# A change to a kernel

A Trainium2 kernel in Tile. Each change is traced through the code before it is run; then its result is given, and at the end why.

## The reference

~~~python
import numpy as np
import jax
import jax.numpy as jnp
def _softmax(x, axis=-1):
    return jax.nn.softmax(x, axis=axis)
def _gelu(x):
    return jax.nn.gelu(x, approximate=True)
def _silu(x):
    return jax.nn.silu(x)
def _sigmoid(x):
    return jax.nn.sigmoid(x)
def _layernorm(x, axis=-1, eps=1e-05):
    m = jnp.mean(x, axis=axis, keepdims=True)
    v = jnp.var(x, axis=axis, keepdims=True)
    return (x - m) / jnp.sqrt(v + eps)
def _scatter_add(tgt, idx, src, axis=0):
    return tgt.at[idx].add(src)
def _segment_sum(src, seg, n):
    return jax.ops.segment_sum(src, seg, n)
kernel_name = 'mk_recurrent_d1_jaxref_r8_1856e0'
def setup_inputs(seed: int=0):
    np.random.seed(seed)
    _w = jnp.asarray
    def _L0_attn_setup():
        import math
        import jax, jax.numpy as jnp
        import numpy as np
        N_HEADS = 32
        ALIBI_BIAS_MAX = 8
        def _alibi_slopes(n_heads, alibi_bias_max=8):
            _n = 2 ** math.ceil(math.log2(n_heads))
            m = jnp.arange(1, _n + 1, dtype=jnp.float32) * (alibi_bias_max / _n)
            slopes = 1.0 / jnp.power(2.0, m)
            if _n != n_heads:
                slopes = jnp.concatenate([slopes[1::2], slopes[::2]])[:n_heads]
            return slopes
        key = jax.random.key(seed)
        k1, k2, k3 = jax.random.split(key, 3)
        B, S, D = (1, 256, 512)
        x = jax.random.normal(k1, (B, S, D), dtype=jnp.float32)
        w_qkv = jax.random.normal(k2, (3 * D, D), dtype=jnp.float32) * 0.02
        b_qkv = jnp.zeros((3 * D,), dtype=jnp.float32)
        w_out = jax.random.normal(k3, (D, D), dtype=jnp.float32) * 0.02
        b_out = jnp.zeros((D,), dtype=jnp.float32)
        return {'x': x, 'w_qkv': w_qkv, 'b_qkv': b_qkv, 'w_out': w_out, 'b_out': b_out}
    _L0_attn_in = _L0_attn_setup()
    def _L0_ffn_setup():
        import jax, jax.numpy as jnp
        import numpy as np
        _TRIPLES = [(1, 2, 3), (1, 4, 5), (1, 7, 6), (2, 4, 6), (2, 5, 7), (3, 4, 7), (3, 6, 5)]
        def _oct_struct():
            S = np.zeros((8, 8, 8), np.float32)
            S[0, 0, 0] = 1.0
            for i in range(1, 8):
                S[0, i, i] = 1.0
                S[i, 0, i] = 1.0
                S[i, i, 0] = -1.0
            for a, b, c in _TRIPLES:
                for x, y, z in ((a, b, c), (b, c, a), (c, a, b)):
                    S[x, y, z] = 1.0
                    S[y, x, z] = -1.0
            return jnp.asarray(S)
        S_OCT = _oct_struct()
        N_EMBD = 512
        HIDDEN = 1366
        def ternary_dequant(W):
            scale = jnp.mean(jnp.abs(W))
            Wq = scale * jnp.clip(jnp.round(W / scale), -1.0, 1.0)
            return W + jax.lax.stop_gradient(Wq - W)
        def oct_ternary_linear(xp, W):
            Wq = ternary_dequant(W)
            M = jnp.einsum('jik,jod->koid', S_OCT, Wq)
            return jnp.einsum('...id,koid->...ko', xp, M)
        key = jax.random.key(seed)
        k1, k2, k3, k4 = jax.random.split(key, 4)
        B, T = (2, 256)
        d8, h8 = (N_EMBD // 8, HIDDEN // 8)
        std_in = 1.0 / np.sqrt(N_EMBD)
        std_h = 1.0 / np.sqrt(HIDDEN)
        return {'x': jax.random.normal(k1, (B, T, N_EMBD), jnp.float32), 'w_gate': jax.random.normal(k2, (8, h8, d8), jnp.float32) * std_in, 'w_up': jax.random.normal(k3, (8, h8, d8), jnp.float32) * std_in, 'w_down': jax.random.normal(k4, (8, d8, h8), jnp.float32) * std_h}
    _L0_ffn_in = _L0_ffn_setup()
    _d = {'L0_attn_x': _L0_attn_in['x'], 'L0_attn_w_qkv': _L0_attn_in['w_qkv'], 'L0_attn_b_qkv': _L0_attn_in['b_qkv'], 'L0_attn_w_out': _L0_attn_in['w_out'], 'L0_attn_b_out': _L0_attn_in['b_out'], 'L0_ffn_w_gate': _L0_ffn_in['w_gate'], 'L0_ffn_w_up': _L0_ffn_in['w_up'], 'L0_ffn_w_down': _L0_ffn_in['w_down']}
    _x0 = _d['L0_attn_x']
    _d['L0_attn_x'] = jax.random.normal(jax.random.fold_in(jax.random.key(seed), 1), (2, 1024, 512), dtype=_x0.dtype)
    del _x0
    return _d
def reference(L0_attn_x, L0_attn_w_qkv, L0_attn_b_qkv, L0_attn_w_out, L0_attn_b_out, L0_ffn_w_gate, L0_ffn_w_up, L0_ffn_w_down):
    def _L0_attn_ref(x, w_qkv, b_qkv, w_out, b_out):
        import math
        import jax, jax.numpy as jnp
        import numpy as np
        N_HEADS = 32
        ALIBI_BIAS_MAX = 8
        def _alibi_slopes(n_heads, alibi_bias_max=8):
            _n = 2 ** math.ceil(math.log2(n_heads))
            m = jnp.arange(1, _n + 1, dtype=jnp.float32) * (alibi_bias_max / _n)
            slopes = 1.0 / jnp.power(2.0, m)
            if _n != n_heads:
                slopes = jnp.concatenate([slopes[1::2], slopes[::2]])[:n_heads]
            return slopes
        B, S, D = x.shape
        H = N_HEADS
        hd = D // H
        qkv = jnp.einsum('bsd,od->bso', x, w_qkv) + b_qkv
        q, k, v = jnp.split(qkv, 3, axis=-1)
        q = q.reshape(B, S, H, hd)
        k = k.reshape(B, S, H, hd)
        v = v.reshape(B, S, H, hd)
        scale = 1.0 / math.sqrt(hd)
        scores = jnp.einsum('bqhd,bkhd->bhqk', q, k) * scale
        slopes = _alibi_slopes(H, ALIBI_BIAS_MAX)
        positions = jnp.arange(1 - S, 1, dtype=jnp.float32)
        alibi = slopes[:, None] * positions[None, :]
        scores = scores + alibi[None, :, None, :]
        causal = jnp.arange(S)[:, None] >= jnp.arange(S)[None, :]
        scores = jnp.where(causal[None, None, :, :], scores, jnp.float32(-1000000000.0))
        attn = jax.nn.softmax(scores, axis=-1)
        out = jnp.einsum('bhqk,bkhd->bqhd', attn, v).reshape(B, S, D)
        return jnp.einsum('bsd,od->bso', out, w_out) + b_out
    def _L0_ffn_ref(x, w_gate, w_up, w_down):
        import jax, jax.numpy as jnp
        import numpy as np
        _TRIPLES = [(1, 2, 3), (1, 4, 5), (1, 7, 6), (2, 4, 6), (2, 5, 7), (3, 4, 7), (3, 6, 5)]
        def _oct_struct():
            S = np.zeros((8, 8, 8), np.float32)
            S[0, 0, 0] = 1.0
            for i in range(1, 8):
                S[0, i, i] = 1.0
                S[i, 0, i] = 1.0
                S[i, i, 0] = -1.0
            for a, b, c in _TRIPLES:
                for x, y, z in ((a, b, c), (b, c, a), (c, a, b)):
                    S[x, y, z] = 1.0
                    S[y, x, z] = -1.0
            return jnp.asarray(S)
        S_OCT = _oct_struct()
        N_EMBD = 512
        HIDDEN = 1366
        def ternary_dequant(W):
            scale = jnp.mean(jnp.abs(W))
            Wq = scale * jnp.clip(jnp.round(W / scale), -1.0, 1.0)
            return W + jax.lax.stop_gradient(Wq - W)
        def oct_ternary_linear(xp, W):
            Wq = ternary_dequant(W)
            M = jnp.einsum('jik,jod->koid', S_OCT, Wq)
            return jnp.einsum('...id,koid->...ko', xp, M)
        B, T, D = x.shape
        xp = x.reshape(B, T, 8, D // 8)
        gate = oct_ternary_linear(xp, w_gate).reshape(B, T, -1)
        up = oct_ternary_linear(xp, w_up).reshape(B, T, -1)
        h = jax.nn.silu(gate) * up
        hp = h.reshape(B, T, 8, h.shape[-1] // 8)
        out = oct_ternary_linear(hp, w_down).reshape(B, T, D)
        return out
    x = L0_attn_x
    xn = _layernorm(x, axis=-1)
    s = _L0_attn_ref(xn, L0_attn_w_qkv, L0_attn_b_qkv, L0_attn_w_out, L0_attn_b_out)
    g = _silu(_L0_ffn_ref(xn, L0_ffn_w_gate, L0_ffn_w_up, L0_ffn_w_down))
    x = x + s * g
    return x
_drawn_inputs = setup_inputs
def setup_inputs(seed=0):
    import zlib
    import numpy as np
    out = dict(_drawn_inputs(seed))
    spreads = {'L0_attn_b_qkv': (0.0, 0.8), 'L0_attn_b_out': (0.0, 0.8)}
    factors = {'L0_attn_w_qkv': 8.0,
     'L0_attn_w_out': 8.0,
     'L0_ffn_w_gate': 5.778,
     'L0_ffn_w_up': 5.581,
     'L0_ffn_w_down': 5.571}
    for name, (base, spread) in spreads.items():
        noise = np.random.default_rng([zlib.crc32(name.encode()), seed]).standard_normal(out[name].shape)
        drawn = base * np.exp(spread * noise) if base else spread * noise
        out[name] = jnp.asarray(drawn.astype(out[name].dtype))
    for name, factor in factors.items():
        out[name] = (out[name] * factor).astype(out[name].dtype)
    return out
~~~

## The kernel

This version passes the check below. Parts that the changes do not touch are left out, as marked.

~~~python
from contextlib import ExitStack
import numpy as np
import concourse.bass as bass
import concourse.tile as tile
from concourse import mybir
from concourse.masks import make_identity
from concourse._compat import with_exitstack
F32 = mybir.dt.float32
F32R = mybir.dt.float32r
BF16 = mybir.dt.bfloat16
AF = mybir.ActivationFunctionType
ALU = mybir.AluOpType
AX = mybir.AxisListType
PSUM = bass.MemoryType.PSUM
DRAM = bass.MemoryType.DRAM
P = 128
B, S, D = 2, 1024, 512
NT = B * S
H, HD = 32, 16
NG = H // 4
KD = D // P
C8, H8 = D // 8, 170
HID = 8 * H8
NM = (HID + P - 1) // P
EPS = 1e-5
# ... lines 26 to 29 left out
def octonion_terms():
# ... lines 31 to 40 left out
    for (j, i, k), sign in s.items():
        assert (i, k) not in terms
        terms[i, k] = (j, sign)
# ... lines 44 to 49 stand in the diff
    tc: tile.TileContext,
    x: bass.AP,
    wqk: bass.AP,
    wv: bass.AP,
    wo: bass.AP,
    bqk: bass.AP,
    bv: bass.AP,
    bo: bass.AP,
    wg: bass.AP,
    wu: bass.AP,
    wd: bass.AP,
    cmask: bass.AP,
    calibi: bass.AP,
    conehot: bass.AP,
    csel: bass.AP,
# ... lines 65 to 70 stand in the diff
    VC = HD + 1
    TT = NT // P
    const = ctx.enter_context(tc.tile_pool(name="const", bufs=1))
    dram = ctx.enter_context(tc.tile_pool(name="dram", bufs=1, space=DRAM))
    spill = ctx.enter_context(tc.tile_pool(name="spill", bufs=2, space=DRAM))
    aw = ctx.enter_context(tc.tile_pool(name="aw", bufs=1))
# ... lines 77 to 81 left out
    wk = ctx.enter_context(tc.tile_pool(name="wk", bufs=2))
    ps_e = ctx.enter_context(tc.tile_pool(name="ps_e", bufs=3, space=PSUM))
    ps_x = ctx.enter_context(tc.tile_pool(name="ps_x", bufs=2, space=PSUM))
    ps_o = ctx.enter_context(tc.tile_pool(name="ps_o", bufs=1, space=PSUM))
    ps_m = ctx.enter_context(tc.tile_pool(name="ps_m", bufs=2, space=PSUM))
# ... lines 87 to 95 stand in the diff
    al_dram = dram.tile([2, H, S], F32, name="al_dram")
    signs_dram = dram.tile([2, 64, HID], F32, name="signs_dram")
    mw = dram.tile([NM, P, 4, P], F32, name="mw")
    wq_raw, wq_tiles = {}, {}
    def load_wq(gp, eng):
        t = wqp.tile([P, 2, KD, 2, 4, 32], F32, tag="wqr", name=f"wqr_{gp[0]}_{gp[1]}")
        for n in range(2):
            pe(
                eng.dma_start(
                    out=t[:, n].rearrange("p k w h e -> p (k w h e)"), in_=wqk[2 * gp[1] + n]
                )
            )
        wq_raw[gp] = t
    def compact_wq(gp):
        t = wq_raw.pop(gp)
# ... lines 111 to 117 stand in the diff
        wq_tiles[gp] = w
    q_ring, k_ring = [], []
# ... lines 120 to 137 stand in the diff
        wv_tiles[n] = w
    bqk_sb = aw.tile([P, 2, NP], F32, name="bqk_sb")
    bv_sb = aw.tile([P, D], F32, name="bv_sb")
    mask = aw.tile([P, 512], F32, name="mask")
    bo_sb = aw.tile([P, D], F32, name="bo_sb")
    scale = {n: aw.tile([P, 3], F32, name=f"sc_{n}") for n in "gud"}
    early = ctx.enter_context(tc.tile_pool(name="early", bufs=1))
    wop = ctx.enter_context(tc.tile_pool(name="wop", bufs=1))
    wo_sb = []
    x_tiles = {}
    def load_x(t, eng):
        tag = ("ot", "ot", "oT", "oT", "y", "y", "posb", "scr")[t if t < 8 else 2 + t % 4]
        xt = wk.tile([P, D], F32, tag=tag, name=f"xt_{t}", bufs=1 if t in (6, 7) else 2)
# ... lines 151 to 173 stand in the diff
    def measure(t, n):
        if t % n == 0:
# ... lines 176 to 197 stand in the diff
    ident16 = aw.tile([P, P], BF16, name="ident16")
# ... lines 199 to 206 stand in the diff
            compare_op=ALU.is_ge,
            fill=-BIG,
            base=0,
            channel_multiplier=-1,
        )
    assert all(j == i ^ k for (i, k), (j, _) in TERMS.items())
# ... lines 213 to 224 stand in the diff
        w = home.tile([P, 8, H8], F32, tag=tag, name=f"w_{name}")
        pe(eng.dma_start(out=w[0:64].rearrange("p j o -> p (j o)"), in_=src))
        pairs = src.rearrange("p (j s o) -> p j s o", s=2, o=H8)
        swapped = w[64:128].rearrange("p (j s) o -> p j s o", s=2)
        for n in range(2):
            pe(eng.dma_start(out=swapped[:, :, n, :], in_=pairs[:, :, 1 - n, :]))
        w_tiles[name] = w
# ... lines 232 to 238 stand in the diff
        part = w_tiles.pop((name, "sum"))
# ... lines 240 to 256 stand in the diff
    def expand_down(kp, half):
# ... lines 258 to 264 stand in the diff
                scale=sgn["d"][:, kp, k : k + 1],
            )
    def turn_down(kp, first):
        m = nat[kp].rearrange("p k o -> p (k o)")
        last = min(first + 4, NM)
        pt = ps_m.tile([P, 4, P], F32, tag="m", name=f"ptd_{kp}_{first}")
        for mt in range(first, last):
            fs = min(P, HID - mt * P)
# ... lines 273 to 303 stand in the diff
        return k_ring[(2 * (b * NG + g) + half) % 5]
# ... lines 305 to 311 stand in the diff
            if (b, hh) not in v_tiles:
                begin_v(b, hh)
            if c == 0:
                box[kt] = ps_m.tile([P, 512], F32, tag="m", name=f"pv_{b}_{hh}_{kt}")
            ps = box[kt]
            pe(
                nc.tensor.matmul(
                    ps[:, 0:256],
                    lhsT=xnT[:, c, b * S + kt * P : b * S + (kt + 1) * P],
                    rhs=wv_tiles[2 * b + hh][:, c, :],
# ... lines 322 to 324 left out
            )
# ... lines 326 to 332 stand in the diff
                    ps[:, 0:256].rearrange("p (h d) -> p h d", d=HD),
                    bv_sb[:, hh * 256 : (hh + 1) * 256].rearrange("p (h d) -> p h d", d=HD),
                    ALU.add,
# ... lines 336 to 341 left out
    def qk_items(b, gp):
        box = {}
        def product(which, c, kt):
# ... lines 345 to 351 left out
            if kt == 0:
                box["ps"] = ps_m.tile([P, 512], F32, tag="m", name=f"pqk_{b}_{gp}_{which}_{c}")
            ps = box["ps"]
            pe(
                nc.tensor.matmul(
                    ps,
                    lhsT=wq_tiles[b, gp][:, kt, which, :],
                    rhs=xnT[:, kt, b * S + c * 512 : b * S + (c + 1) * 512],
                    start=(kt == 0),
                    stop=(kt == KD - 1),
                )
# ... lines 363 to 378 stand in the diff
                in_=st.bitcast(F32),
            )
        return [
            (858, lambda w=w, c=c, kt=kt: product(w, c, kt), "qk" if kt == KD - 1 else None)
# ... lines 383 to 386 left out
    def heads(t, l, g, first, n):
        lo = (g % 2) * 64
        return t[l, lo : lo + 64, first : first + n].rearrange("(h d) n -> d h n", d=HD)
# ... lines 390 to 407 stand in the diff
    def max_items(b, g, qc):
        tiles = {}
        def begin():
            for name in ("left", "mx")[1 - qc :]:
                tiles[name] = wk.tile([P, 4, 4], F32, tag=name, name=f"{name}_{b}_{g}_{qc}")
        def products(tl, first, count, c, n):
            ps = ps_x.tile([P, 512], F32, tag="x", name=f"s1_{b}_{g}_{4 * qc + tl}_{c}_{first}")
            for j in range(count):
                pe(
                    nc.tensor.matmul(
                        ps[:, j * n : (j + 1) * n],
                        lhsT=q_of(b, g, qc)[0 : NR - 2, first + j, tl * P : (tl + 1) * P],
# ... lines 420 to 424 left out
            return ps[:, 0 : count * n].rearrange("p (h n) -> p h n", n=n)
        def left(tl, i):
# ... lines 427 to 446 stand in the diff
        for tl in range(4):
            if qc:
                for i in range(4):
                    items.append((1, 512, False, lambda tl=tl, i=i: left(tl, i)))
            count = (4, 2, 1, 1)[tl]
            for i in range(0, 4, count):
                items.append(
                    (
                        count,
                        (tl + 1) * P,
                        True,
                        lambda tl=tl, i=i, count=count: diagonal(tl, i, count),
                    )
                )
        return items, tiles
# ... lines 462 to 472 stand in the diff
        for tl in range(4):
            pe(
                nc.tensor.transpose(
                    ps[0:8, tl * P : (tl + 1) * P],
                    tiles["rm"][:, tl].rearrange("p l h -> p (l h)"),
                    ident,
# ... lines 479 to 487 stand in the diff
    p_tiles, po_tiles = {}, {}
# ... lines 489 to 505 left out
    def exp_step(b, g, qc, n, i, pieces):
# ... lines 507 to 511 left out
        ps = ps_e.tile([P, 512], F32, tag="e", name=f"s2_{b}_{g}_{qc}_{n}_{i}")
# ... lines 513 to 523 left out
    def mask_step(ps, pieces):
        if len(pieces) == 1:
            out, rhs = ps[:, 0:P], mask16[:, 0, :]
        else:
            step = pieces[1][2]
            out = ps.rearrange("p (c n) -> p c n", n=P)[:, 0 :: step // P, :]
            rhs = mask16
        pe(nc.tensor.matmul(out, lhsT=ident16, rhs=rhs, start=False, stop=True))
# ... lines 532 to 538 stand in the diff
            po_tiles[b, g, qc] = ps_o.tile([P, 512], F32, tag="po", name=f"po_{b}_{g}_{qc}")
        po = po_tiles[b, g, qc]
        v = v_tiles[b, g // 4]
        p = p_tiles.pop((b, g, qc, n)).rearrange("p h n -> p (h n)")
        part = 256 if n == last else 512
        for kt, c0, w in cell:
            for i in range(4):
                h = (g % 4) * 4 + i
                pe(
                    nc.tensor.matmul(
                        po[32 * i : 32 * i + 32, 512 - w : 512],
                        lhsT=v[:, kt, h * VC : h * VC + 32],
                        rhs=p[:, i * part + c0 : i * part + c0 + w],
                        start=(n == 0),
                        stop=(n == last),
                    )
# ... lines 555 to 561 stand in the diff
        o = op.tile([P, 4, 64], F32, tag="o", name=f"o_{b}_{g}_{qc}")
        pt = ps_m.tile([P, 4, 4, 32], F32, tag="m", name=f"pt_{b}_{g}_{qc}")
        for tl in range(4):
            pe(
                nc.tensor.transpose(
                    pt[:, tl, :, :].rearrange("p h e -> p (h e)"),
                    posb[:, tl * P : (tl + 1) * P],
                    ident,
# ... lines 570 to 591 stand in the diff
            turned_out[0] += 1
            pt = ps_m.tile([P, 512], F32, tag="m", name=f"pot_{b}_{t}")
            for c in range(KD):
                pe(
                    nc.tensor.transpose(
                        pt[:, c * P : (c + 1) * P],
                        ot[:, c * P : (c + 1) * P],
                        ident,
# ... lines 600 to 606 stand in the diff
            if c == 0:
                box["now"] = ps_m.tile([P, 512], F32, tag="m", name=f"pout_{n}")
            ps = box["now"]
            pe(
                nc.tensor.matmul(
                    ps,
                    lhsT=turned[t][:, c, :],
                    rhs=wo_sb[0][:, c, :],
# ... lines 615 to 617 left out
            )
# ... lines 619 to 626 stand in the diff
        def go_on(t):
# ... lines 628 to 661 left out
        lo, hi = (at[u] if u >= 0 else int(u * size[1]) for u in (first, last))
# ... lines 663 to 675 left out
        for hh in range(2):
# ... lines 677 to 688 left out
        for gp in range(2 - 2 * b, NP):
# ... lines 690 to 731 left out
    def put(items):
        lead_in.extend((-1, None, it) for it in items)
    def quick(emit):
        lead_in.append((-1, None, (0, emit, "none")))
    def later(emit, model=None, need=None, cost=0, kind="none"):
        behind.append((emit, model, need, cost, kind, int(begin[0] * (size[0] + size[1]) / 2)))
    def set_known(key, t):
# ... lines 739 to 745 stand in the diff
    begin = [0]
# ... lines 747 to 764 left out
    def more_tokens(t0):
# ... lines 766 to 776 left out
        for t in range(t0, t0 + 4):
# ... lines 778 to 781 left out
            )
# ... lines 783 to 810 stand in the diff
    lead_in += [(d // 4, None, it) for d, it in zip(due, vs)]
# ... lines 812 to 823 left out
    for kp in range(4):
        begin[0] = 1.4 + 0.3 * kp
        spread(kp, 0)
        spread(kp, 1)
        for f in range(0, NM, 4):
            later(lambda kp=kp, f=f: turn_down(kp, f), None, ("e", kp), 436, "t")
    later(lambda: set_known("weights", 0))
# ... lines 831 to 837 stand in the diff
        more_tokens(t0)
# ... lines 839 to 879 left out
        n, part = divmod(fills[0], 4)
# ... lines 881 to 1037 left out
    def step():
# ... lines 1039 to 1048 left out
        if masks:
            ps, pieces, after = masks.pop(0)
# ... lines 1051 to 1060 left out
        left[0] = RUN
# ... lines 1062 to 1067 left out
    def fetch_signs():
        w_again.append(wqp.tile([P, 8, H8], F32, tag="wqr", name="w_again_0"))
        w_again.append(vp.tile([P, 8, H8], F32, tag="v", name="w_again_1"))
# ... lines 1071 to 1079 stand in the diff
        try_fetch()
        if not w_again and unit_of(exps, E[0]) >= NU - 5:
            fetch_signs()
# ... lines 1083 to 1088 stand in the diff
        k_ring[3],
        k_ring[4],
        q_ring[3],
        k_ring[1],
        q_ring[2],
        k_ring[0],
# ... lines 1095 to 1099 left out
    def split(tb):
        src = xnT[:, :, tb * 512 : (tb + 1) * 512]
        if tb % 2 == 0:
            xh, xl = q_ring[0], q_ring[1]
        else:
            if "odd" not in halves:
                halves["odd"] = (
                    wqp.tile([P, KD, 512], F32R, tag="wqr", name="xh_odd"),
# ... lines 1108 to 1119 stand in the diff
            for kt in range(KD):
                f = 0
                while f < fs:
                    k, o = divmod(mt * P + f, H8)
                    size = min(fs - f, H8 - o)
                    dst = fw[mt][:, 4 * n + kt, f : f + size]
# ... lines 1126 to 1134 stand in the diff
        pg = ps_x.tile([P, 512], F32, tag="x", name=f"pg_{tb}_{mt}")
        pu = ps_x.tile([P, 512], F32, tag="x", name=f"pu_{tb}_{mt}")
        for n0, ps in ((0, pg), (4, pu)):
            for kt in range(KD):
                for n, part in enumerate(halves[tb]):
                    pe(
                        nc.tensor.matmul(
                            ps[:fs, :],
                            lhsT=fw[mt][:, n0 + kt, 0:fs],
                            rhs=part[:, kt, :],
                            start=(kt == 0 and n == 0),
                            stop=(kt == KD - 1 and n == 1),
# ... lines 1147 to 1161 stand in the diff
            homes = [(ps_m, "m")] * 2 if tb % 2 else [(ps_e, "e"), (ps_o, "po")]
            homes += [(ps_e, "e")] * 2
            downs[tb] = [
                home.tile([P, 512], F32, tag=tag, name=f"pd_{tb}_{st}")
                for st, (home, tag) in enumerate(homes)
            ]
        hs = [downs.pop((tb, mt)) for mt in mts]
        for st, pd in enumerate(downs[tb]):
            for k, mt in enumerate(mts):
                fs = min(P, HID - mt * P)
                for n in range(2):
                    pe(
                        nc.tensor.matmul(
                            pd,
                            lhsT=hs[k][:fs, n, st * P : (st + 1) * P],
                            rhs=fw[mt][:fs, 8:12, :].rearrange("p s n -> p (s n)"),
                            start=(mt == 0 and n == 0),
                            stop=(mt == NM - 1 and n == 1),
                        )
                    )
        if mts[-1] < NM - 1:
            return
# ... lines 1184 to 1202 stand in the diff
    s_tiles = []
    split(0)
    for mt in range(2):
        expand_in(mt)
    for mt in range(NM):
        load_fw(mt)
    work = [(tb, mt) for tb in range(NT // 512) for mt in range(NM)]
    for n, (tb, mt) in enumerate(work):
# ... lines 1211 to 1236 left out
    mask = np.where(
        np.arange(512)[None, :] - 384 > np.arange(P)[:, None], np.float32(-BIG), np.float32(0.0)
    ).astype(np.float32)
# ... lines 1240 to 1252 left out
    w, bias = a["L0_attn_w_qkv"], a["L0_attn_b_qkv"]
    wqk = np.zeros((NG, P, KD, 2, 4, 32), w.dtype)
# ... lines 1255 to 1272 left out
def kernel(**inputs):
# ... lines 1274 to 1276 left out
    arrays, args = {}, []
    for name, v in _layout(inputs).items():
        v = np.ascontiguousarray(v)
        arrays[f"in_{name}_dram"] = v
        args.append(
            nc.dram_tensor(
# ... lines 1283 to 1285 left out
    args.append(nc.dram_tensor("out_0_dram", (NT, D), F32, kind="ExternalOutput").ap())
# ... lines 1287 to 1290 left out
~~~

## The check

Each version is built for the chip and then run in the instruction-level simulator with its race detector on. The run must end, and the outputs must be finite and agree with the reference within bounds. A version can fail by a data race, a semaphore race, a deadlock, NaN or inf, wrong values, a read of memory that it has not written, or a refusal by the build. The simulator fills memory that was never written with NaN and refuses most reads of bytes that still belong to an earlier tile. Tile gives a tile its slot at its first write; tiles of one tag take their slots in the order in which the code first writes them, while other ready work may be reordered; a deadlock over slots is found when the kernel is built. The race detector takes semaphore waits and drains, with what follows from them, as order. Queue order serves between TensorE's matmuls and transposes, except in the row-tile case below; on another engine it does not order a compute instruction's write after an earlier compute instruction's read, whatever the distance. It also counts as data races, when nothing orders them, two engines on one PSUM bank and 32-partition quadrant, reads included; two matmuls from different row tiles of one tiling mode into one bank and quadrant; and two Pool instructions in which different Q7 cores both read or both write the same 16 partitions, the cores being counted from each operand's start partition. A wait on an engine's compute instruction covers its earlier compute instructions. Most reads of SBUF or PSUM bytes last written under another tensor's name are refused, padding included.

## Change 1, to the kernel above

~~~diff
--- before.py
+++ after.py
@@ -44,6 +44,15 @@
     assert len(terms) == 64
     return terms
 TERMS = octonion_terms()
+class InOrder:
+    def __init__(self, tc, engine, held):
+        self._tc, self._engine, self._held = tc, engine, held
+    def __getattr__(self, name):
+        issue = getattr(self._engine, name)
+        def held(*args, **kwargs):
+            ins = issue(*args, **kwargs)
+            return self._tc.keep_in_program_order(ins) if self._held else ins
+        return held
 @with_exitstack
 def kernel_body(
     ctx: ExitStack,
@@ -65,6 +74,10 @@
     out: bass.AP,
 ):
     nc = tc.nc
+    held = [True]
+    act_, dve_, pool_, sp_ = (
+        InOrder(tc, engine, held) for engine in (nc.scalar, nc.vector, nc.gpsimd, nc.sync)
+    )
     def pe(ins):
         return tc.keep_in_program_order(ins)
     NP = NG // 2
@@ -87,9 +100,9 @@
     ident = const.tile([P, P], F32, name="ident")
     make_identity(nc, ident)
     eps = const.tile([P, 1], F32, name="eps")
-    nc.vector.memset(eps, EPS)
+    dve_.memset(eps, EPS)
     ones = const.tile([64, P], F32, name="ones")
-    nc.vector.memset(ones, 1.0)
+    dve_.memset(ones, 1.0)
     xnT = const.tile([P, KD, NT], F32, name="xnT")
     att = dram.tile([TT, P, D], F32, name="att")
     proj = dram.tile([TT, P, D], F32, name="proj")
@@ -111,7 +124,7 @@
         w = wqp.tile([P, KD, 2, P], F32, tag="wq", name=f"wq_{gp[0]}_{gp[1]}")
         for n in range(2):
             for k in range(KD):
-                nc.gpsimd.tensor_copy(
+                pool_.tensor_copy(
                     w[:, k, :, n * 64 : (n + 1) * 64].rearrange("p w (h d) -> p w h d", d=HD),
                     t[:, n, k, :, :, 0:HD],
                 )
@@ -120,18 +133,18 @@
     def add_ring(pool, qs, ks):
         for n in range(qs):
             q = pool.tile([P, 4, 512], F32R, name=f"q_stack{len(q_ring)}")
-            nc.gpsimd.memset(q[64:128].bitcast(F32), 0.0)
-            nc.gpsimd.memset(q[64:66].bitcast(F32), 1.0)
+            pool_.memset(q[64:128].bitcast(F32), 0.0)
+            pool_.memset(q[64:66].bitcast(F32), 1.0)
             q_ring.append(q)
         for n in range(ks):
             k = pool.tile([P, 4, 512], F32R, name=f"k_stack{len(k_ring)}")
-            eng = nc.vector if len(k_ring) < 2 else nc.gpsimd
+            eng = dve_ if len(k_ring) < 2 else pool_
             eng.memset(k[64:128].bitcast(F32), -1.0)
             k_ring.append(k)
     wv_tiles = {}
     def load_wv(n):
         w = wqp.tile([P, KD, D // 2], F32, tag="wv", name=f"wv_{n}")
-        nc.sync.dma_start(
+        sp_.dma_start(
             out=w,
             in_=wv.rearrange("(k p) n -> p k n", p=P)[:, :, n % 2 * 256 : n % 2 * 256 + 256],
         )
@@ -151,23 +164,23 @@
         pe(eng.dma_start(out=xt, in_=x[t * P : (t + 1) * P, :]))
         x_tiles[t] = xt
     warm = wk.tile([64, 1], F32, tag="rs1", name="warm")
-    nc.scalar.activation(warm, ones[:, 0:1], AF.Sqrt)
+    act_.activation(warm, ones[:, 0:1], AF.Sqrt)
     for t in range(8):
-        load_x(t, nc.sync)
-    load_wq((0, 0), nc.scalar)
+        load_x(t, sp_)
+    load_wq((0, 0), act_)
     load_wv(0)
     for n in range(2):
         for i in range(4):
-            nc.sync.dma_start(
+            sp_.dma_start(
                 out=bqk_sb[n * 64 + i * HD : n * 64 + (i + 1) * HD, :, :],
                 in_=bqk[i * 32 : i * 32 + HD, :].rearrange(
                     "d (w g n) -> d w g n", w=2, n=2
                 )[:, :, :, n],
             )
     al_sb = stg.tile([P, S], F32, tag="st", name="al_sb")[0:H, :]
-    nc.gpsimd.dma_start(out=al_sb, in_=calibi)
-    nc.gpsimd.dma_start(out=mask, in_=cmask)
-    nc.gpsimd.dma_start(out=bv_sb, in_=bv.partition_broadcast(P))
+    pool_.dma_start(out=al_sb, in_=calibi)
+    pool_.dma_start(out=mask, in_=cmask)
+    pool_.dma_start(out=bv_sb, in_=bv.partition_broadcast(P))
     add_ring(early, 1, 2)
     xn_tiles = {}
     moments = {}
@@ -176,22 +189,22 @@
             moments[t // n * n] = wk.tile([P, n, 2], F32, tag=f"mv{n}", name=f"mv_{t}")
         mv = moments[t // n * n]
         st = wk.tile([P, 6], F32, tag="lst", name=f"lst_{t}")
-        nc.vector.bn_stats(st, x_tiles[t])
-        nc.vector.bn_aggr(mv[:, t % n, :], st)
+        dve_.bn_stats(st, x_tiles[t])
+        dve_.bn_aggr(mv[:, t % n, :], st)
     def root(t, n):
         mv = moments[t]
         sd = wk.tile([P, n], F32, tag=f"sd{n}", name=f"sd_{t}")
-        nc.scalar.activation(sd, mv[:, :, 1], AF.Sqrt, bias=eps)
+        act_.activation(sd, mv[:, :, 1], AF.Sqrt, bias=eps)
         rs = wk.tile([P, n], F32, tag=f"rs{n}", name=f"rs_{t}")
-        nc.vector.reciprocal(rs, sd)
+        dve_.reciprocal(rs, sd)
         nb = wk.tile([P, n], F32, tag=f"nb{n}", name=f"nb_{t}")
-        nc.vector.scalar_tensor_tensor(nb, mv[:, :, 0], -1.0, rs, ALU.mult, ALU.mult)
+        dve_.scalar_tensor_tensor(nb, mv[:, :, 0], -1.0, rs, ALU.mult, ALU.mult)
         moments[t] = rs, nb
     def normal(t, n):
         rs, nb = moments[t // n * n]
         i = t % n
         xt = x_tiles.pop(t)
-        nc.scalar.activation(
+        act_.activation(
             xt, xt, AF.Identity, bias=nb[:, i : i + 1], scale=rs[:, i : i + 1]
         )
         xn_tiles[t] = xt
@@ -199,8 +212,8 @@
     mask16 = aw.tile([P, 2, P], BF16, name="mask16")
     def make_mask():
         make_identity(nc, ident16)
-        nc.gpsimd.memset(mask16, 0.0)
-        nc.gpsimd.affine_select(
+        pool_.memset(mask16, 0.0)
+        pool_.affine_select(
             out=mask16,
             in_=mask16,
             pattern=[[0, 2], [1, P]],
@@ -213,12 +226,12 @@
     sgn = {n: const.tile([P, 4, 8], F32, name=f"sgn_{n}") for n in "id"}
     def make_signs():
         for n, term in (("i", lambda r, c: TERMS[r, c][1]), ("d", lambda r, c: TERMS[c, r][1])):
-            nc.gpsimd.memset(sgn[n], 1.0)
+            pool_.memset(sgn[n], 1.0)
             for row in range(8):
                 for col in range(8):
                     if term(row, col) < 0:
                         lo = (row % 2) * 64
-                        nc.gpsimd.memset(sgn[n][lo : lo + 64, row // 2, col : col + 1], -1.0)
+                        pool_.memset(sgn[n][lo : lo + 64, row // 2, col : col + 1], -1.0)
     w_tiles = {}
     def load_weight(src, name, eng):
         home, tag = (pp, "p") if name == "g" else (vp, "v")
@@ -232,7 +245,7 @@
     def ternary_sum(name):
         w = w_tiles[name][0:64].rearrange("p j o -> p (j o)")
         part = wk.tile([64, 1], F32, tag="wsum", name=f"wsum_{name}")
-        nc.vector.tensor_reduce(part, w, AX.X, ALU.add, apply_absolute_value=True)
+        dve_.tensor_reduce(part, w, AX.X, ALU.add, apply_absolute_value=True)
         w_tiles[name, "sum"] = part
     def ternary_total(name):
         tot = ps_m.tile([P, 512], F32, tag="m", name=f"tot_{name}")
@@ -240,17 +253,17 @@
         pe(nc.tensor.matmul(tot[:, 0:1], lhsT=ones, rhs=part, start=True, stop=True))
         sc = scale[name]
         n = 1.0 / (64 * HID)
-        nc.vector.tensor_scalar_mul(sc[:, 0:1], tot[:, 0:1], n)
-        nc.vector.tensor_scalar_mul(sc[:, 1:2], sc[:, 0:1], 0.5)
-        nc.vector.tensor_scalar_mul(sc[:, 2:3], sc[:, 0:1], -0.5)
+        dve_.tensor_scalar_mul(sc[:, 0:1], tot[:, 0:1], n)
+        dve_.tensor_scalar_mul(sc[:, 1:2], sc[:, 0:1], 0.5)
+        dve_.tensor_scalar_mul(sc[:, 2:3], sc[:, 0:1], -0.5)
     def ternary_signs(name):
         w = w_tiles[name].rearrange("p j o -> p (j o)")
         sc = scale[name]
         q = wop.tile([P, HID], F32, tag="wo", name=f"q_{name}")
-        nc.vector.tensor_scalar(q, w, sc[:, 2:3], None, ALU.is_lt)
-        nc.vector.scalar_tensor_tensor(w, w, sc[:, 1:2], q, ALU.is_gt, ALU.subtract)
+        dve_.tensor_scalar(q, w, sc[:, 2:3], None, ALU.is_lt)
+        dve_.scalar_tensor_tensor(w, w, sc[:, 1:2], q, ALU.is_gt, ALU.subtract)
     def keep_signs(n, name):
-        nc.sync.dma_start(
+        sp_.dma_start(
             out=signs_dram[n], in_=w_tiles[name][0:64].rearrange("p j o -> p (j o)")
         )
     nat = {}
@@ -258,7 +271,7 @@
         if half == 0:
             nat[kp] = wop.tile([P, 8, H8], F32, tag="wo", name=f"m_d_{kp}")
         for k in range(4 * half, 4 * half + 4):
-            nc.scalar.activation(
+            act_.activation(
                 nat[kp][:, k, :],
                 w_tiles["d"][:, k ^ kp * 2, :],
                 AF.Identity,
@@ -273,31 +286,31 @@
             pe(nc.tensor.transpose(pt[:fs, mt - first, :], m[:, mt * P : mt * P + fs], ident))
         md = wk.tile([P, 4, P], F32R, tag="ot", name=f"md_{kp}_{first}")
         full = min(last, HID // P) - first
-        nc.scalar.copy(md[:, 0:full, :], pt[:, 0:full, :])
-        nc.gpsimd.dma_start(
+        act_.copy(md[:, 0:full, :], pt[:, 0:full, :])
+        pool_.dma_start(
             out=mw[first : first + full, :, kp, :].rearrange("m p n -> p m n"),
             in_=md[:, 0:full, :].bitcast(F32),
         )
         if last == NM:
             fs = HID - (NM - 1) * P
-            nc.scalar.copy(md[:fs, full, :], pt[:fs, full, :])
-            nc.gpsimd.dma_start(out=mw[NM - 1, 0:fs, kp, :], in_=md[:fs, full, :].bitcast(F32))
+            act_.copy(md[:fs, full, :], pt[:fs, full, :])
+            pool_.dma_start(out=mw[NM - 1, 0:fs, kp, :], in_=md[:fs, full, :].bitcast(F32))
     def alibi_parts():
         for n in range(2):
             home, tag = (stg, "st") if n else (wop, "wo")
             part = home.tile([P, S], F32R, tag=tag, name=f"al_{n}")[0:H, :]
             if n == 0:
-                nc.vector.tensor_copy(part, al_sb)
+                dve_.tensor_copy(part, al_sb)
                 high = part
             else:
-                nc.vector.tensor_tensor(part, al_sb, high.bitcast(F32), ALU.subtract)
-            nc.sync.dma_start(out=al_dram[n], in_=part.bitcast(F32))
+                dve_.tensor_tensor(part, al_sb, high.bitcast(F32), ALU.subtract)
+            sp_.dma_start(out=al_dram[n], in_=part.bitcast(F32))
     def norm_item(t):
         pt = ps_m.tile([P, KD, P], F32, tag="m", name=f"ptx_{t}")
         xn = xn_tiles.pop(t)
         for c in range(KD):
             pe(nc.tensor.transpose(pt[:, c, :], xn[:, c * P : (c + 1) * P], ident))
-        nc.scalar.copy(xnT[:, :, t * P : (t + 1) * P], pt)
+        act_.copy(xnT[:, :, t * P : (t + 1) * P], pt)
     def q_of(b, g, half):
         return q_ring[(2 * (b * NG + g) + half) % 4]
     def k_of(b, g, half):
@@ -305,7 +318,7 @@
     v_tiles, parts = {}, {}
     def begin_v(b, hh):
         v_tiles[b, hh] = vp.tile([P, 8, 16 * VC + 16], F32, tag="v", name=f"v_{b}_{hh}")
-        nc.gpsimd.memset(v_tiles[b, hh], 1.0)
+        pool_.memset(v_tiles[b, hh], 1.0)
     def v_items(b, hh):
         box = {}
         def product(kt, c):
@@ -326,7 +339,7 @@
             if (kt, c) == (7, KD - 1) and 2 * b + hh < 2 * B - 1:
                 load_wv(2 * b + hh + 1)
             if c == KD - 1:
-                nc.vector.tensor_tensor(
+                dve_.tensor_tensor(
                     v_tiles[b, hh][:, kt, 0 : 16 * VC].rearrange("p (h e) -> p h e", e=VC)[
                         :, :, 0:HD
                     ],
@@ -363,16 +376,16 @@
             )
             n = b * NP + gp + 1
             if (which, c, kt) == (1, n > 1, KD - 1) and n < B * NP:
-                load_wq((n // NP, n % NP), nc.scalar)
+                load_wq((n // NP, n % NP), act_)
             if kt < KD - 1:
                 return
             bias = bqk_sb[:, which, gp : gp + 1]
             st = stg.tile([P, 2, 512], F32R, tag="st", name=f"st_{b}_{gp}_{which}_{c}")
-            nc.scalar.activation(st[:, 0, :], ps, AF.Identity, bias=bias)
-            nc.vector.scalar_tensor_tensor(
+            act_.activation(st[:, 0, :], ps, AF.Identity, bias=bias)
+            dve_.scalar_tensor_tensor(
                 st[:, 1, :], ps, bias, st[:, 0, :].bitcast(F32), ALU.add, ALU.subtract
             )
-            nc.sync.dma_start(
+            sp_.dma_start(
                 out=parts[b, gp][which][:, :, c * 512 : (c + 1) * 512].rearrange(
                     "l p n -> p l n"
                 ),
@@ -390,18 +403,18 @@
     def fill_k(b, g, half):
         k = k_of(b, g, half)
         for r in range(4):
-            nc.sync.dma_start(
+            sp_.dma_start(
                 out=k[r * HD : (r + 1) * HD].bitcast(F32),
                 in_=heads(parts[b, g // 2][1], r % 2, g, half * 512, 512),
             )
-        nc.sync.dma_start(
+        sp_.dma_start(
             out=k[64:66].bitcast(F32),
             in_=al_dram[:, 4 * g : 4 * g + 4, half * 512 : half * 512 + 512],
         )
     def fill_q(b, g, half):
         q = q_of(b, g, half)
         for r in range(4):
-            nc.sync.dma_start(
+            sp_.dma_start(
                 out=q[r * HD : (r + 1) * HD].bitcast(F32),
                 in_=heads(parts[b, g // 2][0], r // 2, g, half * 512, 512),
             )
@@ -427,20 +440,20 @@
             if (tl, i) == (0, 0):
                 begin()
             ps = products(tl, i, 1, 0, 512)
-            nc.vector.tensor_reduce(tiles["left"][:, tl, i : i + 1], ps, AX.X, ALU.max)
+            dve_.tensor_reduce(tiles["left"][:, tl, i : i + 1], ps, AX.X, ALU.max)
         def diagonal(tl, first, count):
             if (qc, tl, first) == (0, 0, 0):
                 begin()
             n = (tl + 1) * P
             ps = products(tl, first, count, qc, n)
             block = ps[:, :, tl * P : n]
-            nc.vector.tensor_tensor(
+            dve_.tensor_tensor(
                 block,
                 block,
                 mask[:, 384:512].rearrange("p (h n) -> p h n", h=1).to_broadcast([P, count, P]),
                 ALU.add,
             )
-            nc.vector.tensor_reduce(
+            dve_.tensor_reduce(
                 tiles["mx"][:, tl, first : first + count], ps, AX.X, ALU.max
             )
         items = []
@@ -462,11 +475,11 @@
     def split_max(b, g, qc, tiles):
         mx = tiles["mx"]
         if qc:
-            nc.vector.tensor_tensor(mx, mx, tiles["left"], ALU.max)
+            dve_.tensor_tensor(mx, mx, tiles["left"], ALU.max)
         rm = wk.tile([P, 4, 2, 4], F32, tag="rm", name=f"rm_{b}_{g}_{qc}")
         tiles["rm"] = rm
-        nc.vector.tensor_copy(rm[:, :, 0, :].bitcast(F32R), mx)
-        nc.vector.tensor_tensor(rm[:, :, 1, :], mx, rm[:, :, 0, :], ALU.subtract)
+        dve_.tensor_copy(rm[:, :, 0, :].bitcast(F32R), mx)
+        dve_.tensor_tensor(rm[:, :, 1, :], mx, rm[:, :, 0, :], ALU.subtract)
     def place_max(b, g, qc, tiles):
         q = q_of(b, g, qc)
         ps = ps_m.tile([P, 512], F32, tag="m", name=f"pm_{b}_{g}_{qc}")
@@ -479,9 +492,9 @@
                 )
             )
         mr = wk.tile([8, 512], F32R, tag="mr", name=f"mr_{b}_{g}_{qc}", bufs=1)
-        nc.scalar.copy(mr, ps[0:8, :])
+        act_.copy(mr, ps[0:8, :])
         for n in range(2):
-            nc.gpsimd.dma_start(
+            pool_.dma_start(
                 out=q[NR - 2 + n : NR - 1 + n].bitcast(F32),
                 in_=mr[4 * n : 4 * n + 4, :].bitcast(F32),
             )
@@ -532,7 +545,7 @@
     def exp_of(b, g, qc, n, i, ps):
         p = p_tiles[b, g, qc, n].rearrange("p h n -> p (h n)")
         c = i * 512 if n < 4 * qc + 2 else i * 256
-        nc.scalar.activation(p[:, c : c + 512], ps, AF.Exp, scale=0.25)
+        act_.activation(p[:, c : c + 512], ps, AF.Exp, scale=0.25)
     def value_step(b, g, qc, n, cell):
         last = 4 * qc + 2
         if n == 0:
@@ -555,7 +568,7 @@
                 )
         if n == last:
             posb = wk.tile([P, 512], F32, tag="posb", name=f"posb_{b}_{g}_{qc}", bufs=1)
-            nc.scalar.copy(posb, po)
+            act_.copy(posb, po)
             po_tiles[b, g, qc] = posb
     def normalise(b, g, qc):
         posb = po_tiles.pop((b, g, qc))
@@ -570,22 +583,22 @@
                 )
             )
         rl = wk.tile([P, 4, 4, 1], F32, tag="rl", name=f"rl_{b}_{g}_{qc}")
-        nc.vector.reciprocal(rl, pt[:, :, :, HD : HD + 1])
-        nc.vector.tensor_tensor(
+        dve_.reciprocal(rl, pt[:, :, :, HD : HD + 1])
+        dve_.tensor_tensor(
             o.rearrange("p t (h d) -> p t h d", d=HD),
             pt[:, :, :, 0:HD],
             rl.to_broadcast([P, 4, 4, HD]),
             ALU.mult,
         )
         n = b * (S // P) + 4 * qc
-        nc.sync.dma_start(
+        sp_.dma_start(
             out=att[n : n + 4, :, g * 64 : (g + 1) * 64].rearrange("t p n -> p t n"), in_=o
         )
     def out_items(b, qc):
         turned, fetched, box = {}, {}, {}
         def fetch(t):
             ot = wk.tile([P, D], F32, tag="ot", name=f"ot_{b}_{t}")
-            nc.sync.dma_start(out=ot, in_=att[b * (S // P) + t])
+            sp_.dma_start(out=ot, in_=att[b * (S // P) + t])
             fetched[t] = ot
         def turn(t):
             ot = fetched.pop(t)
@@ -600,7 +613,7 @@
                     )
                 )
             oT = wk.tile([P, KD, P], F32, tag="oT", name=f"oT_{b}_{t}")
-            nc.scalar.copy(oT.rearrange("p c q -> p (c q)"), pt)
+            act_.copy(oT.rearrange("p c q -> p (c q)"), pt)
             turned[t] = oT
         def product(t, c):
             n = b * (S // P) + t
@@ -619,8 +632,8 @@
             if c < KD - 1:
                 return
             y = wk.tile([P, D], F32, tag="y", name=f"y_{n}")
-            nc.vector.tensor_tensor(y, ps, bo_sb, ALU.add)
-            nc.sync.dma_start(out=proj[n], in_=y)
+            dve_.tensor_tensor(y, ps, bo_sb, ALU.add)
+            sp_.dma_start(out=proj[n], in_=y)
         def first():
             fetch(4 * qc)
             fetch(4 * qc + 1)
@@ -739,7 +752,7 @@
         known[key] = t
     def load_later(w, name):
         later(
-            lambda: load_weight(w, name, nc.scalar),
+            lambda: load_weight(w, name, act_),
             lambda: set_known(("l", name), now[0] + 9000),
             ("k", name),
         )
@@ -783,28 +796,36 @@
             later(lambda t=t: norm_item(t), None, ("n", t), 436, "t")
     def load_wo():
         wo_sb.append(wop.tile([P, KD, D], F32, tag="wo", name="wo_sb"))
-        pe(nc.gpsimd.dma_start(out=bo_sb, in_=bo.partition_broadcast(P)))
-        pe(nc.gpsimd.dma_start(out=wo_sb[0], in_=wo.rearrange("(k p) n -> p k n", p=P)))
+        pool_.dma_start(out=bo_sb, in_=bo.partition_broadcast(P))
+        pool_.dma_start(out=wo_sb[0], in_=wo.rearrange("(k p) n -> p k n", p=P))
     idle = ps_e.tile([P, 512], F32, tag="e", name="idle")
     for n in range(20):
         pe(nc.tensor.matmul(idle[:, 0:P], lhsT=ones, rhs=ones, start=True, stop=True))
     qk, vs = qk_items(0, 0), v_items(0, 0)
-    for t in range(8):
+    def tokens(t):
         measure(t, 1)
         root(t, 1)
         normal(t, 1)
-        if t == 3:
-            compact_wq((0, 0))
-            alibi_parts()
+    def norm_of(t):
+        put([(436, lambda: norm_item(t), "t", ("n", t))])
+    make_mask()
+    compact_wq((0, 0))
+    add_ring(early, 1, 0)
+    make_signs()
+    load_weight(wg, "g", pool_)
     known.update({("n", t): 7500 + 1600 * t for t in range(8)})
     known.update({("l", "g"): 40000})
-    add_ring(early, 1, 0)
-    make_mask()
-    make_signs()
-    load_weight(wg, "g", nc.gpsimd)
-    put([(436, lambda t=t: norm_item(t), "t", ("n", t)) for t in range(4)])
-    put(qk[0:4] + qk[8:12])
-    put([(436, lambda t=t: norm_item(t), "t", ("n", t)) for t in range(4, 8)])
+    tokens(0)
+    tokens(1)
+    for t in range(4):
+        norm_of(t)
+        quick(lambda t=t: tokens(t + 2))
+    put(qk[0:4])
+    quick(lambda: tokens(6))
+    put(qk[8:12])
+    quick(lambda: (tokens(7), alibi_parts()))
+    for t in range(4, 8):
+        norm_of(t)
     put(qk[4:8] + qk[12:16])
     quick(lambda: (begin_v(0, 0), compact_wq((0, 1)), add_ring(early, 2, 3)))
     due = [int(size[0] * n / len(vs)) for n in range(len(vs))]
@@ -831,7 +852,7 @@
     for t0 in (8, 12):
         begin[0] = 3 if t0 == 8 else 5.4
         later(
-            lambda t0=t0: [load_x(t, nc.sync) for t in range(t0, t0 + 4)],
+            lambda t0=t0: [load_x(t, sp_) for t in range(t0, t0 + 4)],
             lambda: set_known("x", now[0] + 9000),
         )
         begin[0] += 0.4
@@ -1071,9 +1092,9 @@
         for n, w in enumerate(w_again):
             pairs = signs_dram[n].rearrange("p (j s o) -> p j s o", s=2, o=H8)
             swapped = w[64:128].rearrange("p (j s) o -> p j s o", s=2)
-            nc.sync.dma_start(out=w[0:64].rearrange("p j o -> p (j o)"), in_=signs_dram[n])
+            sp_.dma_start(out=w[0:64].rearrange("p j o -> p (j o)"), in_=signs_dram[n])
             for m in range(2):
-                nc.sync.dma_start(out=swapped[:, :, m, :], in_=pairs[:, :, 1 - m, :])
+                sp_.dma_start(out=swapped[:, :, m, :], in_=pairs[:, :, 1 - m, :])
     left = [RUN]
     while E[0] < len(exps) or V[0] < len(vals) or S_[0] < len(side) or norms or behind:
         try_fill()
@@ -1083,6 +1104,7 @@
         if not step():
             now[0] += 500
             assert now[0] < 1e8
+    held.clear()
     fw = []
     for t in [
         k_ring[2],
@@ -1108,12 +1130,12 @@
                     vp.tile([P, KD, 512], F32R, tag="v", name="xl_odd"),
                 )
             xh, xl = halves["odd"]
-        nc.gpsimd.tensor_copy(xh, src)
-        nc.vector.tensor_tensor(xl, src, xh, ALU.subtract)
+        pool_.tensor_copy(xh, src)
+        dve_.tensor_tensor(xl, src, xh, ALU.subtract)
         halves[tb] = (xh, xl)
     def load_fw(mt):
         fs = min(P, HID - mt * P)
-        nc.sync.dma_start(out=fw[mt][:fs, 8:12, :].bitcast(F32), in_=mw[mt, 0:fs])
+        sp_.dma_start(out=fw[mt][:fs, 8:12, :].bitcast(F32), in_=mw[mt, 0:fs])
     def expand_in(mt):
         fs = min(P, HID - mt * P)
         for n in range(2):
@@ -1126,9 +1148,9 @@
                     src = w_again[n][:, k ^ kt * 2, o : o + size]
                     sign = sgn["i"][:, kt, k : k + 1]
                     if n:
-                        nc.vector.tensor_scalar_mul(dst, src, sign)
+                        dve_.tensor_scalar_mul(dst, src, sign)
                     else:
-                        nc.scalar.activation(dst, src, AF.Identity, scale=sign)
+                        act_.activation(dst, src, AF.Identity, scale=sign)
                     f += size
     def gate_up(tb, mt):
         fs = min(P, HID - mt * P)
@@ -1147,15 +1169,15 @@
                         )
                     )
         sg = wk.tile([P, 512], F32, tag="oT", name=f"sg_{tb}_{mt}")
-        nc.scalar.activation(sg[:fs, :], pg[:fs, :], AF.Silu, scale=scale["g"][:fs, 0:1])
+        act_.activation(sg[:fs, :], pg[:fs, :], AF.Silu, scale=scale["g"][:fs, 0:1])
         h = wk.tile([P, 512], F32, tag="y", name=f"h_{tb}_{mt}")
-        nc.vector.scalar_tensor_tensor(
+        dve_.scalar_tensor_tensor(
             h[:fs, :], pu[:fs, :], scale["u"][:fs, 0:1], sg[:fs, :], ALU.mult, ALU.mult
         )
         home, tag = (wqp, "wq") if (tb * NM + mt) % 3 == 2 else (stg, "st")
         hs = home.tile([P, 2, 512], F32R, tag=tag, name=f"hs_{tb}_{mt}")
-        nc.scalar.copy(hs[:fs, 0, :], h[:fs, :])
-        nc.gpsimd.tensor_tensor(hs[:fs, 1, :], h[:fs, :], hs[:fs, 0, :], ALU.subtract)
+        act_.copy(hs[:fs, 0, :], h[:fs, :])
+        pool_.tensor_tensor(hs[:fs, 1, :], h[:fs, :], hs[:fs, 0, :], ALU.subtract)
         downs[tb, mt] = hs
     def down(tb, mts):
         if mts[0] == 0:
@@ -1184,19 +1206,19 @@
         for st, pd in enumerate(downs[tb]):
             n = tb * 4 + st
             ga = wk.tile([P, D], F32, tag="oT", name=f"ga_{n}")
-            nc.scalar.activation(ga, pd, AF.Silu, scale=scale["d"][:, 0:1])
+            act_.activation(ga, pd, AF.Silu, scale=scale["d"][:, 0:1])
             y = wk.tile([P, D], F32, tag="y", name=f"y2_{n}")
-            nc.vector.tensor_tensor(y, ga, s_tiles[st], ALU.mult)
-            eng = nc.vector if st == 3 else nc.gpsimd
+            dve_.tensor_tensor(y, ga, s_tiles[st], ALU.mult)
+            eng = dve_ if st == 3 else pool_
             eng.tensor_tensor(y, y, wo_sb[0][:, st, :], ALU.add)
-            nc.sync.dma_start(out=out[n * P : (n + 1) * P, :], in_=y)
+            sp_.dma_start(out=out[n * P : (n + 1) * P, :], in_=y)
     def load_rest(tb):
         s_tiles[:] = [bv_sb, mask] + [
             wk.tile([P, D], F32, tag=tag, name=f"s_{tag}_{tb}", bufs=1) for tag in ("scr", "posb")
         ]
         for st in range(4):
-            nc.sync.dma_start(out=s_tiles[st], in_=proj[tb * 4 + st])
-        nc.sync.dma_start(
+            sp_.dma_start(out=s_tiles[st], in_=proj[tb * 4 + st])
+        sp_.dma_start(
             out=wo_sb[0],
             in_=x[tb * 512 : (tb + 1) * 512, :].rearrange("(s p) n -> p s n", p=P),
         )
~~~

### Trace

1. Hunks in order.
- `InOrder` wraps an engine and passes each result to `tc.keep_in_program_order` while `held` is non-empty.
- `act_`, `dve_`, `pool_`, `sp_` replace `nc.scalar`, `nc.vector`, `nc.gpsimd`, `nc.sync` at the printed sites. Operands, shapes and tags stay the same.
- `load_wo` drops its two `pe(...)`.
- The lead-in is rewritten. `make_mask`, `compact_wq((0, 0))`, `add_ring(early, 1, 0)`, `make_signs` and `load_weight(wg, ...)` now come before the token work. `tokens(t)` is spread among `norm_item` and `qk` items. `alibi_parts` moves from after token 3 to after `qk[8:12]`.
- `held.clear()` stands before the feed-forward part.

2. The wrapper. `held = [True]` is truthy, and the four proxies share that list. `held.clear()` leaves `[]`, which is falsy, so `... if self._held else ins` returns the bare instruction from there on. `__getattr__` is reached only for names not set on the proxy, and `_tc`, `_engine`, `_held` are set in `__init__`. `make_identity(nc, ident)` still receives `nc`, so no proxy enters that helper. The proxy adds no operand, so engine and memory legality are unchanged at every site.

3. Are some instructions held twice? `load_x` runs `pe(eng.dma_start(...))` with `eng = sp_`; `load_wq` and `load_weight` do the same with `act_` or `pool_`. `keep_in_program_order` then sees one instruction twice. Its body is not printed and the Trainium skill does not say. `pe` was already applied to DMAs on these queues, so the call accepts non-TensorE instructions. The repeated call stays a residual risk.

4. Lead-in by hand: is each `x_tiles` and `xn_tiles` entry made before it is popped? `tokens(0)` and `tokens(1)` are emitted directly. The list then holds norm 0, tokens 2, norm 1, tokens 3, norm 2, tokens 4, norm 3, tokens 5, `qk[0:4]`, tokens 6, `qk[8:12]`, tokens 7 with `alibi_parts`, norms 4 to 7. Every `norm_item(t)` follows `tokens(t)`. The lambda binds `t=t`, and `norm_of` binds its parameter, so no late binding occurs. Both `qk[0:4]` and `qk[8:12]` carry `kt` 0 to 3 of one half. If those are the two `c=0` products, they read `xnT` columns 0 to 511, which norms 0 to 3 wrote. The upper-half items follow norms 4 to 7. The arguments of the item list are partly printed, and the old order made the same split.

5. Held order can deadlock where a new tile's first write precedes, in code, the last access of the tile whose slot it needs, on a chain through the same engine. The changed order makes tag `st` the first place to try. First writes are now `al_sb` (Pool DMA), `st` A after `qk[0:4]`, `st` B after `qk[8:12]`, then `al_1` in `alibi_parts`. `al_sb` stays live until `dve_.tensor_tensor(part, al_sb, ...)`, after A and B. The `stg` count is left out; `al_1` is written while `al_sb` is read, so it is at least two.

6. Running that with two slots: `al_sb` takes one and A the other. A's accessors are `act_.activation`, `dve_.scalar_tensor_tensor` and the `sp_.dma_start` to `parts`, all earlier in code than B. Slots come from a free pool, so B takes A's slot once that DMA lands, while `al_sb` keeps its own. B's store is likewise issued before `alibi_parts`, so `al_1` takes B's slot. Strict rotation would have made B wait for `al_sb`, whose reads follow B on the held DVE, a cycle; the free pool avoids it.

7. Tag `wo`: `al_0` is written in `alibi_parts`. Its last reads are the subtraction and the store in the same call. The next users, `q_{name}`, belong to the weight chain, for which `("l", "g")` is known at 40000, long after the lead-in. No inversion.

8. Could `fill_k` read `al_dram` before `alibi_parts` is emitted? Dependencies follow code order, so an earlier emission would read unwritten DRAM. `try_fill()` runs at each loop turn, and the `qk` items for the first half end right before the quick entry. The fill condition is in left-out lines. The quick entry costs 0 and sits directly behind, so it runs before simulated time moves far; a fill gated on the store's landing would come after it. This cannot be settled from the printed lines.

9. Small tags of `tokens`: `mv1`, `lst`, `sd1`, `rs1`, `nb1` have two buffers. `root` and `normal` of token t finish in code before token t+1 begins, so the third tile's predecessor has no later reader. `warm` in `rs1` has only one write.

10. x tiles. Tokens 0 to 7 use `ot`, `oT`, `y` twice each and `posb`, `scr` once each. Norm 7 closes them within the lead-in. Tokens 8 to 11 use `oT` and `y`, and tokens 12 to 15 reuse these. `load_x(12..15)` on held SP needs the `norm_item` calls for 8 and up, queued with `later` ahead of it, in the batch that begins at 3 against 5.4. `out_items` also uses `oT` and `y`, but a batch's `qc` rows need all eight groups, well after 5.4 units. No crossing shows.

11. Weight staging: `compact_wq((0, 0))` on Pool waits for the ACT queue's DMA, issued earlier, with no return path. `compact_wq((0, 1))` follows `qk[12:16]`, so old `wq` readers precede it, and `load_wq` for (0, 1) was issued inside `qk`. `load_wv(n+1)` is issued after the last matmul reading `wv_n`. In `fetch_signs`, the `v` slot is wanted from unit NU-5, when `v_1_0` has served its groups. These orders agree with code order.

12. PSUM and data races: a hold only narrows reordering, and Tile's semaphores still cover all dependencies. `tokens` touches no PSUM, so `ps_m` with two banks sees `norm_item` and `qk` tiles whole, one after another. `load_wo` without `pe` is held by `pool_` anyway.

13. Weighing: code order looks like a valid execution order on every printed chain, so a cycle needs an inversion in left-out scheduling. The riskiest new access is `st` B while `al_sb` is live, closed by `sp_.dma_start(out=parts...)` freeing A first. Next come the hidden fill condition and slot inversions among the `later` items. The forecast is a pass, with deadlock the main alternative.

Verdict before the run: it passes the check (chance of passing: 73 in 100).

### Result

The version produced NaN or inf.

~~~text
NonfiniteError: al_dram_107 has 4096 nan elements, 100%
~~~

## Trying a fix

The message says that a read of `al_dram` found 4096 elements, all NaN. `fill_k` is the printed reader: `al_dram[:, 4 * g : 4 * g + 4, half * 512 : half * 512 + 512]` covers 2 * 4 * 512 = 4096 elements. Only `alibi_parts` writes that tensor. Change 1 moved its call into the quick entry behind `qk[8:12]`. The first-half products end there, so a fill is likely emitted before that entry; a read traced ahead of the stores has no dependency on them. Step 8 raised this but expected the fill later. A repair must trace both stores before any fill can run. A direct call after `tokens(1)`, ahead of the whole lead-in, needs no guess about the hidden fill condition, unlike another queued place. No other printed producer of `al_dram` exists.

~~~diff
--- before.py
+++ after.py
@@ -818,4 +818,5 @@
     tokens(0)
     tokens(1)
+    alibi_parts()
     for t in range(4):
         norm_of(t)
@@ -824,5 +825,5 @@
     quick(lambda: tokens(6))
     put(qk[8:12])
-    quick(lambda: (tokens(7), alibi_parts()))
+    quick(lambda: tokens(7))
     for t in range(4, 8):
         norm_of(t)
~~~

Both stores to `al_dram` are now traced before the scheduling loop starts, so every `fill_k` gets a dependency on them. The early place changes the order of tag `st` to `al_sb`, `al_1`, then the first `st` tile, whose wait ends with a subtraction that stands earlier in code, so no cycle appears. The failing version already got through the build, so deadlock is less likely. A second fault after the first fill remains possible. Chance of passing: 87 in 100.

The patched version passed the check.

The pass confirms that the missing order between the stores to `al_dram` and the fill was the fault; the patched version was not run on a chip. The patch cures it. It gives up one part of the change, the late place of `alibi_parts`, whose DVE and SP work now precedes tokens 2 to 7. Queuing it ahead of `put(qk[0:4])` is an untested alternative. That the fill comes before the quick entry rests on left-out lines, as the try's "likely" says.

## Why change 1 failed

The rule comes from the code and from how Tile tracks dependencies: they follow emission order. A read emitted before the write gets no wait for it; the write waits for the read instead. The printed loop calls `try_fill()` at each turn, apart from `step()`, so a fill need not queue behind the lead-in list.

Before the change, `alibi_parts()` was called directly at `t == 3`, before any item ran, so the fill condition did not matter.

A chip would be harmed as well: rows 64 and 65 of the key stack would take whatever HBM held (not run).

The trace in hindsight. Step 8 asked the right question and then leaned the wrong way: "The quick entry costs 0 and sits directly behind, so it runs before simulated time moves far". It assumed that a zero-cost neighbour in the lead-in list is emitted before any fill, an order that the printed loop does not give. The notion of a fill gated on the store's landing was also supposed, not found.

Step 12 says that "Tile's semaphores still cover all dependencies". They cover those that emission order records. The fill's need of the two stores was not recorded, because the fill was emitted first.

Step 13 then claimed that code order was valid "on every printed chain", although the chain through `al_dram` had just been left unsettled. It ranked the `st` slots first and the fill condition second, and it named deadlock as the main alternative to a pass; the version got through the build and failed by NaN.

To carry over. When a change moves a buffer's writer from straight-line code into a scheduler's queue, find each reader that another part of the scheduler emits. Check that the writer is emitted before each reader that needs its data, since Tile orders by emission. A place before the item that makes the reader ready is enough for that, but it is not the only one.
